# A change to a kernel

A Trainium2 kernel in raw Bass. Each change is traced through the code before it is run; then its result is given, and at the end why.

## The inputs

From the reference program:

~~~python
kernel_name = 'mk_conv_seq_d2_conv_nchw512_80eca2'
~~~

The reference program's inputs, by name, type and shape:

~~~text
x: float32 [8, 512, 32, 32]
L0_conv_Wq: float32 [512, 512]
L0_conv_bq: float32 [512]
L0_conv_Wk: float32 [512, 512]
L0_conv_bk: float32 [512]
L0_conv_Wv: float32 [512, 512]
L0_conv_bv: float32 [512]
L0_conv_Wo: float32 [512, 512]
L0_conv_bo: float32 [512]
L0_conv_gamma: float32 [512]
L0_conv_beta: float32 [512]
L1_conv_gamma: float32 [512]
L1_conv_beta: float32 [512]
L1_conv_w_qkv: float32 [1536, 512]
L1_conv_b_qkv: float32 [1536]
L1_conv_w_proj: float32 [512, 512]
L1_conv_b_proj: float32 [512]
~~~

## The kernel

This version passes the check below. Parts that the changes do not touch are left out, as marked.

~~~python
from contextlib import ExitStack
import numpy as np
import concourse.bass as bass
from concourse import mybir
F32 = mybir.dt.float32
F32R = mybir.dt.float32r
BF16 = mybir.dt.bfloat16
ALU = mybir.AluOpType
ACT = mybir.ActivationFunctionType
AX_X = mybir.AxisListType.X
B, C, N = 8, 512, 1024
P = 128
HEADS = 8
D = C // HEADS
CT = C // P
NT = N // P
HALF = 512
NH = N // HALF
# ... lines 19 to 24 stand in the diff
class Arena:
    def __init__(self, tensor, size):
        self.tensor, self.size, self.at = tensor, size, 0
    def take(self, *shape):
        n = int(np.prod(shape))
        assert self.at + n <= self.size, (self.at, n, self.size)
        view = self.tensor[:, self.at:self.at + n]
        self.at += n
        if len(shape) > 1:
            names = "abcdef"[:len(shape)]
            view = view.rearrange(f"p ({' '.join(names)}) -> p {' '.join(names)}",
                                  **dict(zip(names[1:], shape[1:])))
        return view
def f(ap):
    return ap.bitcast(F32)
def build(nc, x, wq_t, wv_t, wk, wo_t, bq0, bv0, bk0, bo0, gamma0, beta0, gamma1, beta1, w1, bqkv1, bproj1, out):
    y_dram = nc.dram_tensor("y_dram", [B, C, N], F32).ap()
    w1_dram = nc.dram_tensor("w1_dram", [GRAN, P, 2, CT, P], F32R).ap()
    x_v = x.rearrange("b (j p) n -> b p j n", p=P)
    y_v = y_dram.rearrange("b (j p) n -> b p j n", p=P)
# ... lines 45 to 49 left out
    with ExitStack() as ctx:
        def sb(name, shape, dt):
            return ctx.enter_context(nc.sbuf_tensor(name, shape, dt))
        def sem(name):
            return ctx.enter_context(nc.semaphore(name))
        R_SIZE, A_SIZE = 152 * 256, 50 * 256
        r_all = sb("r_all", [P, R_SIZE], F32R)
        a_all = sb("a_all", [P, A_SIZE], F32)
# ... lines 58 to 70 stand in the diff
        stats = a0.take(CT, B * NH, 6)
        group_avg = a0.take(P)
        w32 = y32.rearrange("p a j n -> p a (j n)").rearrange("p a (j m) -> p a j m", j=CT)
# ... lines 74 to 76 left out
        xn = r1.take(2, CT, N)
        q_a = r1.take(2, 2, N)
        k_a = r1.take(2, 2, N)
        k_b = r1.take(2, 2, N)
        q_b = r1.take(2, N)
        hid = r1.take(2, CT, N)
        v_t = a1.take(NT, C)
# ... lines 84 to 93 stand in the diff
        ones64 = s.take(D)
        max2 = s.take(2, NT, NH)
        max_cols = s.take(4, 32)
# ... lines 97 to 100 left out
        gn_in = s.take(CT, B)
        gn_mean = s.take(CT, B)
        x1_mean = s.take(CT, B)
# ... lines 104 to 113 stand in the diff
            return psum[i // 2][:, i % 2, :]
        w_loaded = [sem("w_loaded0"), sem("w_loaded1")]
        consts_loaded = sem("consts_loaded")
        x_loaded = [sem(f"x_loaded{h}") for h in range(NH)]
        y_stored = [sem(f"y_stored{h}") for h in range(NH)]
        w_hi_done = sem("w_hi_done")
        w_lo_done = sem("w_lo_done")
        consts_ready = sem("consts_ready")
        dve_step = sem("dve_step")
        pool_step = sem("pool_step")
        x_hi_done = sem("x_hi_done")
        x_lo_done = sem("x_lo_done")
        ring_full = sem("ring_full")
# ... lines 127 to 133 stand in the diff
        c_ready = sem("c_ready")
        y_full = sem("y_full")
        y_ready = sem("y_ready")
# ... lines 137 to 142 left out
        gn_averaged = sem("gn_averaged")
        norm_ready = sem("norm_ready")
        var_ready = sem("var_ready")
# ... lines 146 to 151 stand in the diff
        xn_lo_done = sem("xn_lo_done")
        work_full = sem("work_full")
        work_free = sem("work_free")
# ... lines 155 to 164 left out
        hid_hi_done = sem("hid_hi_done")
        hid_lo_done = sem("hid_lo_done")
        res_loaded = sem("res_loaded")
# ... lines 168 to 175 stand in the diff
        QK, SMAX, SUMS = 2 * NH, 2 * NT * NH, NH
        WORK0 = QK + SMAX + 1 + NT
        WORK = PAIRS * (QK + SMAX + 1 + SUMS) + NT + CT * NH
# ... lines 179 to 182 left out
        def sums_used(b, p, last):
            if p == 0:
                return b * WORK + (WORK0 - CT * NH - (NT - 5))
            return b * WORK + (WORK0 + p * (NEXT + SUMS) + (0 if last and p == PAIRS - 1 else QK // 2))
        def proj_used(b, t, last):
# ... lines 188 to 194 left out
        ONE = 1
        class Tally:
# ... lines 197 to 200 left out
            def next(self):
                self.n += 1
                return self.base + self.n, bank(6 + self.n % 2)
            def upto(self, n=0):
# ... lines 205 to 215 stand in the diff
                sp.dma_start(to, of).then_inc(consts_loaded, 16)
            for to, of in ((bo_c, bo0), (bk_c, bk0), (g0_c, gamma0), (b0_c, beta0), (g1_c, gamma1), (b1_c, beta1),
                           (bp_c, bproj1), (bqkv_c, bqkv1)):
                with nc.allow_non_contiguous_dma(reason="a bias column, 2 KB in all"):
                    sp.dma_start(to, column(of)).then_inc(consts_loaded, 16)
# ... lines 221 to 241 stand in the diff
            def load_stream(slot, first):
                sp.dma_start(f(w_s[:, slot].rearrange("p g a j m -> p g (a j m)")), pieces(first, 2)).then_inc(ws_loaded[slot], 16)
            def load_y(b, us_):
                for u in us_:
                    if u >= 2:
                        sp.wait_ge(xn_lo_done, b * NH * CT + u - 1)
# ... lines 248 to 256 stand in the diff
                sp.wait_ge(work_full, qk_used(b, 0))
                load_stream(0, 6)
                sp.wait_ge(work_full, qk_used(b, 1))
                load_stream(1, 10 if last else 0)
                if not last:
                    load_y(b + 1, range(2))
                if not last:
                    load_y(b + 1, range(2, NH * CT))
                sp.wait_ge(work_full, qk_used(b, 2))
                load_stream(0, 8)
                if not last:
                    sp.wait_ge(work_full, qk_used(b, 3))
                    load_stream(1, 10)
                sp.wait_ge(pv_done, ONE + (b + 1) * PAIRS * NT)
                sp.wait_ge(sum_step, ONE + (b + 1) * PAIRS * 2 * (NT - 1))
                sp.dma_start(res32, y_v[b]).then_inc(res_loaded, 16)
                for o in range(CT):
                    sp.wait_ge(work_free, proj_used(b, (o + 1) * NH, last))
# ... lines 275 to 283 left out
        def _(pool):
# ... lines 285 to 323 left out
            for h in range(2):
                pad = slice(D - h * D, 2 * D - h * D)
                pick = slice(D - h * D, D - h * D + NT)
                for to, value in ((q_b[pad, h], 0.0), (k_b[pad, 0, h], 0.0), (k_b[pad, 1, h], 0.0),
# ... lines 328 to 330 left out
                    pool.memset(f(to), value).then_inc(pads_ready, 1)
                    n += 1
            def batch1(b, last):
                for p in range(PAIRS):
                    for i in range(1, NT):
                        for h in range(2):
                            if i == 1 and h == 0:
                                pool.wait_ge(work_full, sums_used(b, p, last))
                            pool.wait_ge(probs_ready, ONE + b * PAIRS * 2 * NT + p * 2 * NT + 2 * i + h + 1)
                            pool.wait_ge(sum_step, ONE + b * PAIRS * 2 * (NT - 1) + p * 2 * (NT - 1) + 2 * (i - 1) + h)
                            pool.tensor_tensor(p_sum[:, h], probs[:, 0, h] if i == 1 else p_sum[:, h],
                                               probs[:, i % 2, h], ALU.add).then_inc(sum_step, 1)
            with pool.Fori(0, B - 1) as b:
                batch1(b, False)
# ... lines 345 to 379 stand in the diff
                    act.wait_ge(y_counted, b * NH * CT)
# ... lines 381 to 394 stand in the diff
                of_k, cols = i // 2, slice(i % 2 * HALF, (i % 2 + 1) * HALF)
                bias = bqkv_c[:, of_k * CT + pair:of_k * CT + pair + 1]
                to = (q_a, k_a)[of_k]
                for h in range(2):
                    rows_ = slice(h * D, h * D + D)
                    act.activation(to[rows_, par, h, cols], ps[rows_, :], ACT.Identity, bias=bias[rows_]).then_inc(qk_hi_done, 1)
                if of_k:
                    act.wait_ge(qk_hi_done, 2 * (count + i + 1))
                    for h in range(2):
                        rows_, others = slice(h * D, h * D + D), slice(D - h * D, 2 * D - h * D)
                        act.activation(k_a[others, par, h, cols], f(k_a[rows_, par, h, cols]), ACT.Copy).then_inc(k_twice, 1)
            def q_b_hi(par):
                for h in range(2):
                    rows_ = slice(h * D, h * D + D)
                    act.activation(q_b[rows_, h], f(q_a[rows_, par, h]), ACT.Copy).then_inc(q_b_ready, 1)
            def hid_hi(b, pair, h):
                cols = slice(h * HALF, (h + 1) * HALF)
                act.wait_ge(o_normed, ONE + b * PAIRS * NH + pair * NH + h + 1)
                act.activation(hid[:, HI, pair, cols], o32[:, cols], ACT.Identity,
                               bias=bqkv_c[:, 2 * CT + pair:2 * CT + pair + 1]).then_inc(hid_hi_done, 1)
            for i, (v, root) in enumerate(((bn_var, bn_scale), (gn_in, gn_tmp))):
                act.wait_ge(var_ready, i + 1)
                act.activation(root, v, ACT.Sqrt).then_inc(root_ready, 1)
            act.sem_inc(probs_ready, ONE)
# ... lines 419 to 425 stand in the diff
            def batch1(b, last):
                work.start(b)
                for p in range(PAIRS):
                    more = p < PAIRS - 1 or not last
# ... lines 430 to 434 left out
                    for i in range(NT):
                        for h in range(2):
                            act.wait_ge(scores_full, pairs * 2 * NT + 2 * i + h + 1)
                            if h == 0 and i >= 2:
                                act.wait_ge(pv_done, ONE + pairs * NT + i - 1)
                            if i >= 2:
                                act.wait_ge(sum_step, ONE + pairs * 2 * (NT - 1) + 2 * (max(i - 2, 1) - 1) + h + 1)
# ... lines 442 to 475 left out
                    act.wait_ge(hid_lo_done, ONE + pairs * NH)
                    act.wait_ge(pv_done, ONE + (pairs + 1) * NT)
                    act.activation(o32, psum[2][:, :, :].rearrange("p a n -> p (a n)"), ACT.Copy).then_inc(o_ready, 1)
# ... lines 479 to 483 left out
                                   bias=res_bias[:, o:o + 1]).then_inc(res_scaled, 1)
            with act.Fori(0, B - 1) as b:
                batch1(b, False)
# ... lines 487 to 523 stand in the diff
                        dve.wait_ge(m_split, b * 2 * CT)
                    for e in range(2):
                        part = slice(e * D, e * D + D)
                        of = bank(g)[part, g % 2 * P + e * D:g % 2 * P + e * D + D]
                        dve.tensor_copy(ms[part, HI, g, part], of).then_inc(dve_step, 1)
                    dve.wait_ge(dve_step, b * STEPS + FIRST + 2 * g + 2)
                    for e in range(2):
                        part = slice(e * D, e * D + D)
                        of = bank(g)[part, g % 2 * P + e * D:g % 2 * P + e * D + D]
# ... lines 533 to 568 stand in the diff
                steps += 1
                ins.then_inc(dve_step, 1)
                dve.wait_ge(dve_step, steps)
            def invert(root, v, tmp):
                then(dve.reciprocal(root, root))
                then(dve.tensor_tensor(tmp, root, root, ALU.mult))
                then(dve.tensor_tensor(tmp, tmp, v, ALU.mult))
                then(dve.tensor_scalar(tmp, tmp, -0.5, 1.5, ALU.mult, ALU.add))
                then(dve.tensor_tensor(root, root, tmp, ALU.mult))
# ... lines 578 to 580 left out
            for j in range(CT):
                dve.bn_aggr(bn_mv[:, j], stats[:, j].rearrange("p a k -> p (a k)")).then_inc(dve_step, 1)
                for b in range(B):
                    dve.bn_aggr(mean_var[:, j, b], stats[:, j, b * NH:(b + 1) * NH].rearrange("p a k -> p (a k)")).then_inc(dve_step, 1)
            steps += CT * (B + 1)
            dve.wait_ge(dve_step, steps)
# ... lines 587 to 594 left out
            dve.tensor_tensor(x1_mean, x1_mean, wide(bn_bias), ALU.add).then_inc(gn_moved, 1)
# ... lines 596 to 600 left out
            then(dve.tensor_tensor(gn_in, mean_var[:, :, :, 1], wide(bn_scale), ALU.mult))
            then(dve.tensor_tensor(gn_in, gn_in, wide(bn_scale), ALU.mult))
            dve.tensor_tensor(gn_in, gn_in, gn_tmp, ALU.add).then_inc(gn_moved, 1)
            dve.wait_ge(gn_averaged, 2)
            dve.tensor_scalar(gn_in, bank(7)[:, 0:CT * B].rearrange("p (j b) -> p j b", b=B), EPS, None, ALU.add).then_inc(var_ready, 1)
            dve.wait_ge(root_ready, 2)
            invert(gn_tmp, gn_in, root_tmp.rearrange("p (j b) -> p j b", b=B))
            then(dve.tensor_tensor(gn_tmp, gn_tmp, wide(g1_c), ALU.mult))
            then(dve.tensor_tensor(xn_scale, gn_tmp, wide(bn_scale), ALU.mult))
            then(dve.tensor_tensor(xn_bias, wide(bn_bias), gn_mean, ALU.subtract))
            then(dve.tensor_tensor(xn_bias, xn_bias, gn_tmp, ALU.mult))
            then(dve.memset(max_cols, 0.0))
# ... lines 613 to 619 stand in the diff
                j, cols = u // NH, slice(u % NH * HALF, (u % NH + 1) * HALF)
                dve.wait_ge(xn_hi_done, b * NH * CT + u + 1)
                dve.tensor_tensor(xn[:, LO, j, cols], y_half[:, u % 2], f(xn[:, HI, j, cols]), ALU.subtract).then_inc(xn_lo_done, 1)
            def qk_lo(pair, par, i, count):
                n, ps = work.next()
                dve.wait_ge(qk_hi_done, 2 * (count + i + 1))
                of_k, cols = i // 2, slice(i % 2 * HALF, (i % 2 + 1) * HALF)
                bias = bqkv_c[:, of_k * CT + pair:of_k * CT + pair + 1]
                for h in range(2):
                    rows_, others = slice(h * D, h * D + D), slice(D - h * D, 2 * D - h * D)
                    to = k_b[rows_, par, h, cols] if of_k else q_a[others, par, h, cols]
                    ins = dve.scalar_tensor_tensor(out=to, in0=ps[rows_, :], scalar=bias[rows_],
# ... lines 632 to 634 left out
            def max_tile(t):
                n, ps = work.next()
                h, tile, half = t // (NT * NH), t // NH % NT, t % NH
# ... lines 638 to 642 left out
            def max_rows(pairs):
# ... lines 644 to 646 left out
                for h in range(2):
                    of = ps[32 * h:32 * h + NT, 0:P].unsqueeze(1).to_broadcast([NT, NT, P])
                    to = q_b[D - h * D:D - h * D + NT, h].rearrange("p (j t) -> p j t", j=NT)
                    ins = dve.tensor_tensor(to, of, mask[32 * h:32 * h + NT, :, :], ALU.mult)
                ins.then_inc(work_free, 1)
            def v_tile(b, i):
# ... lines 653 to 656 left out
                dve.tensor_copy(v_t[:, i], ps).then_inc(work_free, 1)
            def normalise(b, pair, h):
                n, ps = work.next()
                cols, halves = slice(h * HALF, (h + 1) * HALF), b * PAIRS * NH + pair * NH + h
                dve.wait_ge(work_full, n)
                dve.wait_ge(o_normed, ONE + halves)
                dve.reciprocal(recip, ps).then_inc(work_free, 1)
                if h == 0:
                    dve.wait_ge(o_ready, ONE + b * PAIRS + pair + 1)
                dve.wait_ge(work_free, n)
                dve.tensor_tensor(o32[:, cols], o32[:, cols], recip, ALU.mult).then_inc(o_normed, 1)
            def hid_lo(b, pair, h):
                cols = slice(h * HALF, (h + 1) * HALF)
                dve.wait_ge(hid_hi_done, b * PAIRS * NH + pair * NH + h + 1)
                dve.scalar_tensor_tensor(out=hid[:, LO, pair, cols], in0=o32[:, cols],
                                         scalar=bqkv_c[:, 2 * CT + pair:2 * CT + pair + 1],
                                         in1=f(hid[:, HI, pair, cols]), op0=ALU.add, op1=ALU.subtract).then_inc(hid_lo_done, 1)
            dve.sem_inc(hid_lo_done, ONE)
# ... lines 675 to 685 stand in the diff
                max_tile(t)
            max_join()
# ... lines 688 to 690 left out
            def batch1(b, last):
                work.start(b)
                for p in range(PAIRS):
                    more = p < PAIRS - 1 or not last
# ... lines 695 to 733 left out
                for t in range(CT * NH):
                    n, ps = work.next()
                    o, cols = t // NH, slice(t % NH * HALF, (t % NH + 1) * HALF)
                    dve.wait_ge(work_full, n)
                    dve.wait_ge(res_scaled, b * CT + o + 1)
                    dve.tensor_tensor(res32[:, o, cols], ps, res32[:, o, cols], ALU.add).then_inc(work_free, 1)
            with dve.Fori(0, B - 1) as b:
# ... lines 741 to 743 left out
        def _(pe):
            def product(to, pairs):
# ... lines 746 to 807 stand in the diff
                          start=True, stop=True).then_inc(gn_averaged, 1)
            work = Tally()
# ... lines 810 to 814 left out
            def qk_tile(slot, i):
                piece, cols = i // 2, slice(i % 2 * HALF, (i % 2 + 1) * HALF)
                product(next_tile(), [(w_s[:, slot, piece, w, j], xn[:, m, j, cols])
                                      for j in range(CT) for w, m in THREE]).then_inc(work_full, 1)
            def max_tile(par, t):
                h, tile, half = t // (NT * NH), t // NH % NT, t % NH
                pe.matmul(next_tile(), q_a[:, par, h, tile * P:(tile + 1) * P],
                          k_a[:, par, h, half * HALF:(half + 1) * HALF], start=True, stop=True).then_inc(work_full, 1)
            def max_turn(pairs):
                pe.wait_ge(max_ready, pairs + 1)
                pe.transpose(next_tile()[:, 0:P], max_cols.rearrange("p h t -> p (h t)"), eye).then_inc(work_full, 1)
# ... lines 826 to 828 left out
            def scores(pairs, par, i, between):
                for h in range(2):
                    pe.wait_ge(probs_ready, ONE + pairs * 2 * NT + 2 * max(i - 1, 0) + (h + 1 if i else 0))
                    keys = slice(i * P, (i + 1) * P)
                    for first, (k, q) in ((True, (k_a[:, par, h, keys], q_a[:, par, h])), (False, (k_b[:, par, h, keys], q_b[:, h]))):
                        for half in range(NH):
                            last = pe.matmul(psum[h][:, half], k, q[:, half * HALF:(half + 1) * HALF], start=first, stop=not first)
# ... lines 836 to 838 left out
            def weigh(b, p, i, between):
# ... lines 840 to 843 left out
                for half in range(NH):
                    for h in range(2):
                        head = slice((2 * p + h) * D, (2 * p + h + 1) * D)
                        last = pe.matmul(psum[2][h * D:(h + 1) * D, half], v_t[:, i, head],
# ... lines 848 to 851 left out
            def sums(pairs, half):
                ps = next_tile()
                pe.wait_ge(sum_step, ONE + (pairs + 1) * 2 * (NT - 1))
                for h in range(2):
                    last = pe.matmul(ps[h * D:(h + 1) * D, :], ones64, p_sum[:, h, half * HALF:(half + 1) * HALF],
# ... lines 857 to 872 left out
            def batch1(b, last):
# ... lines 874 to 918 left out
                for t in range(CT * NH):
                    o, cols = t // NH, slice(t % NH * HALF, (t % NH + 1) * HALF)
# ... lines 921 to 958 left out
~~~

## The check

Each version is built for the chip and then run in the instruction-level simulator with its race detector on. The run must end, and the outputs must be finite and agree with the reference within bounds. A version can fail by a data race, a semaphore race, a deadlock, NaN or inf, wrong values, a read of memory that it has not written, or a refusal by the build. The simulator fills memory that was never written with NaN and refuses most reads of bytes that still belong to an earlier tile.

## Change 1, to the kernel above

~~~diff
--- before.py
+++ after.py
@@ -19,6 +19,7 @@
 GROUPS = 32
 GC = C // GROUPS
 EPS = 1e-5
+XT_SLOTS = 4
 GRAN = 16
 HI, LO = 0, 1
 THREE = ((HI, HI), (HI, LO), (LO, HI))
@@ -58,13 +59,15 @@
         r0, a0 = Arena(r_all, R_SIZE), Arena(a_all, A_SIZE)
         w_q, w_v, w_k, w_o = (r0.take(2, CT, C) for _ in range(4))
         xs = r0.take(2, CT, N)
-        ks, vs = r0.take(2, 2, C), r0.take(2, 2, C)
-        us, a_s = r0.take(2, CT, C), r0.take(2, CT, C)
+        xt = r0.take(XT_SLOTS, 2, C)
+        gs = us = r0.take(2, CT, C)
+        ts = a_s = r0.take(2, CT, C)
         ms = r0.take(2, CT, P)
         gran_s = r0.take(2, CT, P)
         x32 = a0.take(CT, N)
         y32 = a0.take(2, CT, HALF)
-        kv32 = a0.take(2, C)
+        stage32 = a0.take(2, C)
+        row2 = a0.take(C)
         bias_rows = a0.take(2, C)
         eye_wide = a0.take(C + C - P)
         gran32 = a0.take(CT, P)
@@ -84,10 +87,11 @@
         probs = a1.take(2, 2, N)
         res32 = probs.rearrange("p a h n -> p (a h) n")
         y_half = a1.take(2, HALF)
+        y_first = v_t.rearrange("p (j h) n -> p j (h n)", j=CT)
         p_sum = a1.take(2, N)
         o32 = a1.take(N)
         recip = a1.take(HALF)
-        SMALL = 720
+        SMALL = 724
         small = sb("small", [P, SMALL], F32)
         s = Arena(small, SMALL)
         eye = s.take(P)
@@ -104,10 +108,11 @@
         gn_tmp = s.take(CT, B)
         xn_scale, xn_bias = s.take(CT, B), s.take(CT, B)
         bn_scale, bn_bias, res_bias = s.take(CT), s.take(CT), s.take(CT)
-        c_sum, c_vec = s.take(CT), s.take(CT)
+        c_sum, c_vec, s_col = s.take(CT), s.take(CT), s.take(CT)
         bo_c, bk_c, g0_c, b0_c, g1_c, b1_c, bp_c = (s.take(CT) for _ in range(7))
         bqkv_c = s.take(3 * CT)
         bk_s = sb("bk_s", [P, CT, 2], F32R)
+        s_s = sb("s_s", [P, CT, 2], F32R)
         mask = sb("mask", [64, NT, P], BF16)
         psum = [ctx.enter_context(nc.psum_tensor(f"psum{i}", [P, 2, HALF], F32)) for i in range(4)]
         def bank(i):
@@ -127,7 +132,11 @@
         ring_free = sem("ring_free")
         hi_done = sem("hi_done")
         lo_done = sem("lo_done")
-        kv_used = sem("kv_used")
+        xt_used = sem("xt_used")
+        x_summed = sem("x_summed")
+        g_full = sem("g_full")
+        u_full = sem("u_full")
+        u_ready = sem("u_ready")
         m_full = sem("m_full")
         m_split = sem("m_split")
         c_full = sem("c_full")
@@ -146,6 +155,7 @@
         root_ready = sem("root_ready")
         wv1_loaded = sem("wv1_loaded")
         ws_loaded = [sem("ws_loaded0"), sem("ws_loaded1")]
+        y_first_loaded = sem("y_first_loaded")
         y_half_loaded = [sem("y_half_loaded0"), sem("y_half_loaded1")]
         xn_made = sem("xn_made")
         xn_hi_done = sem("xn_hi_done")
@@ -168,8 +178,9 @@
         res_scaled = sem("res_scaled")
         out_stored = [sem("out_stored0"), sem("out_stored1")]
         block = ctx.enter_context(nc.Block())
-        KV, U0, A0, RING0 = 2 * NT, 2 * NT, 2 * NT + CT, 2 * NT + 2 * CT
-        FREE0 = KV + CT
+        T0, U0, A0, RING0 = NT, NT + CT, NT + 2 * CT, NT + 3 * CT
+        G_S, T_S, U_S, A_S, SPLITS = NT, NT + CT, NT + 2 * CT, NT + 3 * CT, NT + 4 * CT
+        AHEAD = 3
         def ring_bank(t):
             return bank(4 + t % 4)
         PAIRS = CT
@@ -205,11 +216,11 @@
                 return self.base + self.n - n
         @block.sync
         def _(sp):
-            weights = (wq_t, wv_t, wk, wo_t)
+            for h in range(NH):
+                sp.dma_start(x32[:, :, h * HALF:(h + 1) * HALF], x_v[0, :, :, h * HALF:(h + 1) * HALF]).then_inc(x_loaded[h], 16)
+            weights = (wv_t, wq_t, wo_t, wk)
             for w in range(2):
                 sp.dma_start(w32[:, w], rows(weights[w])).then_inc(w_loaded[w], 16)
-            for h in range(NH):
-                sp.dma_start(x32[:, :, h * HALF:(h + 1) * HALF], x_v[0, :, :, h * HALF:(h + 1) * HALF]).then_inc(x_loaded[h], 16)
             for i, (to, of) in enumerate((
                     (bias_rows[:, 0], bq0.rearrange("(a n) -> a n", a=1).to_broadcast([P, C])),
                     (bias_rows[:, 1], bv0.rearrange("(a n) -> a n", a=1).to_broadcast([P, C])))):
@@ -221,21 +232,24 @@
             for w in range(2, 4):
                 sp.wait_ge(w_lo_done, w - 1)
                 sp.dma_start(w32[:, w % 2], rows(weights[w])).then_inc(w_loaded[w % 2], 16)
-            with sp.Fori(0, B - 1) as b:
-                for h in range(NH):
-                    sp.wait_ge(x_lo_done, b * NH + h + 1)
-                    cols = slice(h * HALF, (h + 1) * HALF)
-                    sp.dma_start(x32[:, :, cols], x_v[b + 1, :, :, cols]).then_inc(x_loaded[h], 16)
+            def store_y(b):
                 for h in range(NH):
                     sp.wait_ge(y_ready, b * NH * CT + (h + 1) * CT)
                     sp.dma_start(y_v[b, :, :, h * HALF:(h + 1) * HALF], y32[:, h]).then_inc(y_stored[h], 16)
+            def x_free(b):
+                sp.wait_ge(x_lo_done, (b + 1) * CT)
+                sp.wait_ge(ring_full, b * RING0 + NT)
+            with sp.Fori(0, B - 1) as b:
+                x_free(b)
+                for h in range(NH):
+                    cols = slice(h * HALF, (h + 1) * HALF)
+                    sp.dma_start(x32[:, :, cols], x_v[b + 1, :, :, cols]).then_inc(x_loaded[h], 16)
+                store_y(b)
+            x_free(B - 1)
             for h in range(NH):
-                sp.wait_ge(y_ready, (B - 1) * NH * CT + (h + 1) * CT)
-                sp.dma_start(y_v[B - 1, :, :, h * HALF:(h + 1) * HALF], y32[:, h]).then_inc(y_stored[h], 16)
-            for h in range(NH):
-                sp.wait_ge(y_stored[h], 16 * B)
-            for half in out_stored:
-                sp.sem_inc(half, ONE)
+                sp.wait_ge(y_stored[h], 16 * (B - 1))
+            sp.dma_start(y_first, y_v[0]).then_inc(y_first_loaded, 16)
+            sp.wait_ge(m_full, B * CT)
             sp.wait_ge(gran_stored, GRAN * 16)
             def pieces(first, n):
                 return f(w1_dram[first:first + n].rearrange("g p a j m -> p g (a j m)"))
@@ -248,9 +262,13 @@
                     src = y_v[b, :, u // NH, u % NH * HALF:(u % NH + 1) * HALF]
                     sp.dma_start(y_half[:, u % 2], src).then_inc(y_half_loaded[u % 2], 16)
             load_stream(1, 0)
-            load_y(0, range(NH * CT))
             sp.dma_start(f(w_v1.rearrange("p g a j m -> p g (a j m)")), pieces(3 * CT, CT)).then_inc(wv1_loaded, 16)
             load_stream(0, 2)
+            store_y(B - 1)
+            for h in range(NH):
+                sp.wait_ge(y_stored[h], 16 * B)
+            for half in out_stored:
+                sp.sem_inc(half, ONE)
             sp.wait_ge(work_full, QK)
             load_stream(1, 4)
             def batch1(b, last):
@@ -345,35 +363,44 @@
             batch1(B - 1, True)
         @block.scalar
         def _(act):
-            for w, to in enumerate((w_q, w_v)):
-                act.wait_ge(w_loaded[w], 16)
-                act.activation(to[:, HI], w32[:, w], ACT.Copy).then_inc(w_hi_done, 1)
-            def later_weights():
-                for w, to in ((2, w_k), (3, w_o)):
-                    act.wait_ge(w_loaded[w % 2], 32)
-                    act.activation(to[:, HI], w32[:, w % 2], ACT.Copy).then_inc(w_hi_done, 1)
-            def batch(b, first):
-                for h in range(NH):
-                    cols = slice(h * HALF, (h + 1) * HALF)
-                    act.wait_ge(x_loaded[h], b * 16 + 16)
-                    if not first:
-                        act.wait_ge(y_full, b * NH * CT - CT * (NH - 1 - h))
-                    act.activation(xs[:, HI, :, cols], x32[:, :, cols], ACT.Copy).then_inc(x_hi_done, 1)
+            def hi(to, of):
+                act.activation(to, of, ACT.Copy).then_inc(hi_done, 1)
+            def w_hi(w):
+                act.wait_ge(w_loaded[w % 2], 16 * (w // 2 + 1))
+                act.activation((w_v, w_q, w_o, w_k)[w][:, HI], w32[:, w % 2], ACT.Copy).then_inc(w_hi_done, 1)
+            def xt_hi(b, n, first=False):
+                act.wait_ge(ring_full, b * RING0 + n + 1)
+                if not first or n >= XT_SLOTS:
+                    act.wait_ge(xt_used, b * NT + n - XT_SLOTS + 1)
+                hi(xt[:, n % XT_SLOTS, HI], ring_bank(n))
+            def batch(b, first, last):
+                for n in range(0 if first else AHEAD, NT):
+                    xt_hi(b, n, first)
+                    if 3 <= n < 3 + CT:
+                        if n == 3:
+                            for h in range(NH):
+                                act.wait_ge(x_loaded[h], b * 16 + 16)
+                            if not first:
+                                act.wait_ge(y_full, b * NH * CT)
+                        act.activation(xs[:, HI, n - 3], x32[:, n - 3], ACT.Copy).then_inc(x_hi_done, 1)
+                    if first and n in (3, 5):
+                        w_hi(n // 2 - 1)
+                for g in range(CT):
+                    act.wait_ge(g_full, b * CT + g + 1)
+                    hi(gs[:, HI, g], bank(g))
                 if first:
-                    later_weights()
-                for t in range(KV):
-                    act.wait_ge(ring_free, b * FREE0 + t + 1)
-                    if t // 2 < 2:
-                        act.wait_ge(m_full, b * CT)
-                    else:
-                        act.wait_ge(kv_used, b * (NT - 1) + t // 2 - 1)
-                    act.activation((ks, vs)[t % 2][:, t // 2 % 2, HI], kv32[:, t % 2], ACT.Copy).then_inc(hi_done, 1)
+                    w_hi(2)
+                for o in range(CT):
+                    act.wait_ge(ring_free, b * 2 * CT + o + 1)
+                    hi(ts[:, HI, o], stage32[:, o % 2])
+                if first:
+                    w_hi(3)
                 for g in range(CT):
                     act.wait_ge(ring_full, b * RING0 + U0 + g + 1)
-                    act.activation(us[:, HI, g], ring_bank(U0 + g), ACT.Copy).then_inc(hi_done, 1)
+                    hi(us[:, HI, g], ring_bank(U0 + g))
                 for g in range(CT):
-                    act.wait_ge(ring_free, b * FREE0 + KV + g + 1)
-                    act.activation(a_s[:, HI, g], kv32[:, g % 2], ACT.Copy).then_inc(hi_done, 1)
+                    act.wait_ge(ring_free, b * 2 * CT + CT + g + 1)
+                    hi(a_s[:, HI, g], stage32[:, g % 2])
                 act.wait_ge(c_ready, b + 1)
                 for h in range(NH):
                     act.wait_ge(y_stored[h], b * 16)
@@ -381,14 +408,19 @@
                     for o in range(CT):
                         act.wait_ge(y_full, b * NH * CT + h * CT + o + 1)
                         act.activation(y32[:, h, o], bank(o), ACT.Identity, bias=c_vec[:, o:o + 1]).then_inc(y_ready, 1)
-            batch(0, True)
-            with act.Fori(1, B) as b:
-                batch(b, False)
+                    if h == 0 and not last:
+                        for n in range(AHEAD):
+                            xt_hi(b + 1, n)
+            batch(0, True, False)
+            with act.Fori(1, B - 1) as b:
+                batch(b, False, False)
+            batch(B - 1, False, True)
             work = Tally()
-            def norm_half(b, u):
+            def norm_half(b, u, first=False):
                 j, cols = u // NH, slice(u % NH * HALF, (u % NH + 1) * HALF)
                 act.wait_ge(xn_made, b * NH * CT + u + 1)
-                act.activation(xn[:, HI, j, cols], y_half[:, u % 2], ACT.Copy).then_inc(xn_hi_done, 1)
+                of = y_first[:, j, cols] if first else y_half[:, u % 2]
+                act.activation(xn[:, HI, j, cols], of, ACT.Copy).then_inc(xn_hi_done, 1)
             def qk_hi(b, pair, par, i, count):
                 n, ps = work.next()
                 act.wait_ge(work_full, n)
@@ -419,7 +451,7 @@
             act.sem_inc(o_ready, ONE)
             act.wait_ge(norm_ready, 1)
             for u in range(NH * CT):
-                norm_half(0, u)
+                norm_half(0, u, True)
             for i in range(QK):
                 qk_hi(0, 0, 0, i, 0)
             q_b_hi(0)
@@ -487,37 +519,62 @@
             batch1(B - 1, True)
         @block.vector
         def _(dve):
-            def split_w(w, to):
+            def split_w(w):
+                to = (w_v, w_q, w_o, w_k)[w]
                 dve.wait_ge(w_hi_done, w + 1)
                 dve.tensor_tensor(to[:, LO], w32[:, w % 2], f(to[:, HI]), ALU.subtract).then_inc(w_lo_done, 1)
-            split_w(0, w_q)
-            split_w(1, w_v)
-            dve.wait_ge(consts_loaded, 10 * 16)
-            dve.tensor_copy(bk_s[:, :, HI], bk_c).then_inc(dve_step, 1)
-            dve.wait_ge(dve_step, 1)
-            dve.tensor_tensor(bk_s[:, :, LO], bk_c, f(bk_s[:, :, HI]), ALU.subtract).then_inc(dve_step, 1)
             dve.wait_ge(consts_ready, 1)
-            FIRST, STEPS = 2, 4 * CT // 2 + 1
-            def batch(b, first):
-                for h in range(NH):
-                    cols = slice(h * HALF, (h + 1) * HALF)
-                    dve.wait_ge(x_hi_done, b * NH + h + 1)
-                    dve.tensor_tensor(xs[:, LO, :, cols], x32[:, :, cols], f(xs[:, HI, :, cols]),
-                                      ALU.subtract).then_inc(x_lo_done, 1)
+            FIRST, STEPS = 2, 2 * CT + 1
+            def lo(to, of, hi_part):
+                dve.tensor_tensor(to, of, f(hi_part), ALU.subtract).then_inc(lo_done, 1)
+            def xt_lo(b, n):
+                dve.wait_ge(hi_done, b * SPLITS + n + 1)
+                to = xt[:, n % XT_SLOTS]
+                lo(to[:, LO], ring_bank(n), to[:, HI])
+            def batch(b, first, last):
+                for n in range(0 if first else AHEAD, NT):
+                    xt_lo(b, n)
+                    j = n - 3
+                    if 0 <= j < CT:
+                        if j == 0:
+                            dve.wait_ge(x_summed, b * (CT + 2))
+                            for h in range(NH):
+                                dve.wait_ge(x_loaded[h], b * 16 + 16)
+                        dve.reduce_sum(s_col[:, j:j + 1], x32[:, j], AX_X).then_inc(x_summed, 1)
+                        dve.wait_ge(x_hi_done, b * CT + j + 1)
+                        dve.tensor_tensor(xs[:, LO, j], x32[:, j], f(xs[:, HI, j]), ALU.subtract).then_inc(x_lo_done, 1)
+                    if first and n in (3, 5):
+                        split_w(n // 2 - 1)
+                dve.wait_ge(x_summed, b * (CT + 2) + CT)
+                dve.tensor_copy(s_s[:, :, HI], s_col).then_inc(x_summed, 1)
+                dve.wait_ge(x_summed, b * (CT + 2) + CT + 1)
+                dve.tensor_tensor(s_s[:, :, LO], s_col, f(s_s[:, :, HI]), ALU.subtract).then_inc(x_summed, 1)
+                for g in range(CT):
+                    dve.wait_ge(hi_done, b * SPLITS + G_S + g + 1)
+                    lo(gs[:, LO, g], bank(g), gs[:, HI, g])
                 if first:
-                    split_w(2, w_k)
-                    split_w(3, w_o)
-                def kv_lo(t):
-                    dve.wait_ge(hi_done, b * RING0 + t + 1)
-                    to = (ks, vs)[t % 2][:, t // 2 % 2]
-                    dve.tensor_tensor(to[:, LO], kv32[:, t % 2], f(to[:, HI]), ALU.subtract).then_inc(lo_done, 1)
-                for t in range(KV):
-                    dve.wait_ge(ring_full, b * RING0 + t + 1)
-                    dve.wait_ge(lo_done, b * RING0 + max(0, t - 1))
-                    dve.tensor_tensor(kv32[:, t % 2], ring_bank(t), bias_rows[:, t % 2], ALU.add).then_inc(ring_free, 1)
-                    if t:
-                        kv_lo(t - 1)
-                kv_lo(KV - 1)
+                    split_w(2)
+                    dve.wait_ge(consts_loaded, 10 * 16)
+                    dve.tensor_copy(bk_s[:, :, HI], bk_c).then_inc(dve_step, 1)
+                    dve.wait_ge(dve_step, 1)
+                    dve.tensor_tensor(bk_s[:, :, LO], bk_c, f(bk_s[:, :, HI]), ALU.subtract).then_inc(dve_step, 1)
+                dve.wait_ge(u_full, 2 * b + 1)
+                dve.scalar_tensor_tensor(out=row2[0:2], in0=bias_rows[0:2, 1], scalar=N / 2, in1=bank(3)[0:2, :],
+                                         op0=ALU.mult, op1=ALU.add).then_inc(u_ready, 1)
+                def t_lo(o):
+                    dve.wait_ge(hi_done, b * SPLITS + T_S + o + 1)
+                    lo(ts[:, LO, o], stage32[:, o % 2], ts[:, HI, o])
+                for o in range(CT):
+                    dve.wait_ge(ring_full, b * RING0 + T0 + o + 1)
+                    if not first or o >= 2:
+                        dve.wait_ge(lo_done, b * SPLITS + (T_S + o - 1 if o >= 2 else 0))
+                    dve.scalar_tensor_tensor(out=stage32[:, o % 2], in0=bias_rows[:, 1], scalar=s_col[:, o:o + 1],
+                                             in1=ring_bank(T0 + o), op0=ALU.mult, op1=ALU.add).then_inc(ring_free, 1)
+                    if o:
+                        t_lo(o - 1)
+                t_lo(CT - 1)
+                if first:
+                    split_w(3)
                 for g in range(CT):
                     dve.wait_ge(m_full, b * CT + g + 1)
                     if g == 0:
@@ -533,36 +590,43 @@
                         dve.tensor_tensor(ms[part, LO, g, part], of, f(ms[part, HI, g, part]),
                                           ALU.subtract).then_inc(m_split, 1)
                 for g in range(CT):
-                    dve.wait_ge(hi_done, b * RING0 + U0 + g + 1)
-                    dve.tensor_tensor(us[:, LO, g], ring_bank(U0 + g), f(us[:, HI, g]), ALU.subtract).then_inc(lo_done, 1)
+                    dve.wait_ge(hi_done, b * SPLITS + U_S + g + 1)
+                    lo(us[:, LO, g], ring_bank(U0 + g), us[:, HI, g])
+                dve.wait_ge(u_full, 2 * b + 2)
+                dve.wait_ge(u_ready, 2 * b + 1)
+                dve.tensor_copy(row2[0:2], bank(3)[0:2, :]).then_inc(u_ready, 1)
                 def a_lo(g):
-                    dve.wait_ge(hi_done, b * RING0 + A0 + g + 1)
-                    dve.tensor_tensor(a_s[:, LO, g], kv32[:, g % 2], f(a_s[:, HI, g]), ALU.subtract).then_inc(lo_done, 1)
+                    dve.wait_ge(hi_done, b * SPLITS + A_S + g + 1)
+                    lo(a_s[:, LO, g], stage32[:, g % 2], a_s[:, HI, g])
                 for g in range(CT):
                     dve.wait_ge(ring_full, b * RING0 + A0 + g + 1)
-                    dve.wait_ge(lo_done, b * RING0 + A0 + max(0, g - 1))
-                    dve.tensor_tensor(kv32[:, g % 2], ring_bank(A0 + g), eye_wide[:, C - P - g * P:2 * C - P - g * P],
+                    dve.wait_ge(lo_done, b * SPLITS + A_S + max(0, g - 1))
+                    dve.tensor_tensor(stage32[:, g % 2], ring_bank(A0 + g), eye_wide[:, C - P - g * P:2 * C - P - g * P],
                                       ALU.add).then_inc(ring_free, 1)
                     if g:
                         a_lo(g - 1)
                 a_lo(CT - 1)
                 dve.wait_ge(c_full, b + 1)
                 dve.wait_ge(c_ready, b)
-                dve.reduce_sum(c_sum, bank(3)[:, 0:2 * CT].rearrange("p (o t) -> p o t", t=2), AX_X).then_inc(dve_step, 1)
+                dve.tensor_copy(c_sum, bank(2)[:, 0:2 * CT].rearrange("p (o t) -> p o t", t=2)[:, :, 0]).then_inc(dve_step, 1)
                 dve.wait_ge(dve_step, b * STEPS + FIRST + STEPS)
                 dve.wait_ge(y_ready, b * NH * CT)
                 dve.tensor_tensor(c_vec, c_sum, bo_c, ALU.add).then_inc(c_ready, 1)
                 for h in range(NH):
                     for o in range(CT):
                         dve.wait_ge(y_ready, b * NH * CT + h * CT + o + 1)
-                        if first:
-                            to = stats[:, o, h, :]
+                        if first or last:
+                            to = stats[:, o, b * NH + h, :]
                         else:
                             to = stats[:, o, bass.ds(b * NH + h, 1), :].rearrange("p a k -> p (a k)")
                         dve.bn_stats(to, y32[:, h, o]).then_inc(y_counted, 1)
-            batch(0, True)
-            with dve.Fori(1, B) as b:
-                batch(b, False)
+                    if h == 0 and not last:
+                        for n in range(AHEAD):
+                            xt_lo(b + 1, n)
+            batch(0, True, False)
+            with dve.Fori(1, B - 1) as b:
+                batch(b, False, False)
+            batch(B - 1, False, True)
             steps = FIRST + B * STEPS
             def then(ins):
                 nonlocal steps
@@ -613,7 +677,7 @@
             dve.tensor_tensor(xn_bias, xn_bias, wide(b1_c), ALU.add).then_inc(norm_ready, 1)
             work = Tally()
             def norm(b, u):
-                dve.wait_ge(y_half_loaded[u % 2], b * (NH * CT // 2 * 16) + (u // 2 + 1) * 16)
+                dve.wait_ge(y_half_loaded[u % 2], b * (NH * CT // 2 * 16) - NH * CT // 2 * 16 + (u // 2 + 1) * 16)
                 at = [v[:, u // NH, bass.ds(b, 1)] for v in (xn_scale, xn_bias)]
                 dve.tensor_scalar(y_half[:, u % 2], y_half[:, u % 2], at[0], at[1], ALU.mult, ALU.add).then_inc(xn_made, 1)
             def norm_lo(b, u):
@@ -675,11 +739,16 @@
             dve.sem_inc(o_normed, ONE)
             dve.wait_ge(pads_ready, 10)
             dve.wait_ge(norm_ready, 1)
-            norm(0, 0)
-            for u in range(1, NH * CT + 1):
+            dve.wait_ge(y_first_loaded, 16)
+            for u in range(NH * CT + 1):
                 if u < NH * CT:
-                    norm(0, u)
-                norm_lo(0, u - 1)
+                    j, cols = u // NH, slice(u % NH * HALF, (u % NH + 1) * HALF)
+                    dve.tensor_scalar(y_first[:, j, cols], y_first[:, j, cols], xn_scale[:, j, 0:1], xn_bias[:, j, 0:1],
+                                      ALU.mult, ALU.add).then_inc(xn_made, 1)
+                if u:
+                    j, cols = (u - 1) // NH, slice((u - 1) % NH * HALF, ((u - 1) % NH + 1) * HALF)
+                    dve.wait_ge(xn_hi_done, u)
+                    dve.tensor_tensor(xn[:, LO, j, cols], y_first[:, j, cols], f(xn[:, HI, j, cols]), ALU.subtract).then_inc(xn_lo_done, 1)
             for i in range(QK):
                 qk_lo(0, 0, i, 0)
             for t in range(SMAX):
@@ -746,62 +815,110 @@
                 for i, (w, m) in enumerate(pairs):
                     last = pe.matmul(to, w, m, start=(i == 0), stop=(i == len(pairs) - 1))
                 return last
-            def batch(b, first):
-                def m_products(n):
-                    pe.wait_ge(lo_done, b * RING0 + 2 * n + 2)
-                    if n == 0:
-                        pe.wait_ge(y_ready, b * NH * CT)
+            def transpose_x(b, n, first=False):
+                if n % (NT // NH) == 0:
+                    pe.wait_ge(x_loaded[n // (NT // NH)], b * 16 + 16)
+                if n >= 4:
+                    pe.wait_ge(lo_done, b * SPLITS + n - 3)
+                elif not first:
+                    pe.wait_ge(lo_done, b * SPLITS + n - 3)
+                for j in range(CT):
+                    last = pe.transpose(ring_bank(n)[:, j * P:(j + 1) * P], x32[:, j, n * P:(n + 1) * P], eye)
+                last.then_inc(ring_full, 1)
+            def four_tiles(to, split0, bank_free, stationary, moving, done):
+                def step(o, j):
+                    for i, (w, m) in enumerate(THREE):
+                        last = pe.matmul(to(o), stationary(w, j, o), moving(m, j), start=(j == 0 and i == 0),
+                                         stop=(j == CT - 1 and i == 2))
+                    return last
+                for j in range(2):
+                    pe.wait_ge(lo_done, split0 + j + 1)
+                    for o in range(CT):
+                        if j == 0 and bank_free:
+                            bank_free(o)
+                        step(o, j)
+                pe.wait_ge(lo_done, split0 + CT)
+                for o in range(CT):
+                    step(o, 2)
+                    step(o, 3).then_inc(done, 1)
+            def batch(b, first, last_batch):
+                def gram(n):
+                    pe.wait_ge(lo_done, b * SPLITS + n + 1)
+                    for g in range(CT):
+                        if n == 0 and not first:
+                            pe.wait_ge(y_ready, b * NH * CT - CT + g + 1)
+                        for i, (w, m) in enumerate(THREE):
+                            last = pe.matmul(bank(g), xt[:, n % XT_SLOTS, w, g * P:(g + 1) * P], xt[:, n % XT_SLOTS, m],
+                                             start=(n == 0 and i == 0), stop=(n == NT - 1 and i == 2))
+                        if n == NT - 1:
+                            last.then_inc(g_full, 1)
+                        elif g == CT - 1:
+                            last.then_inc(xt_used, 1)
+                if first:
+                    for n in range(AHEAD):
+                        transpose_x(b, n, first)
+                for n in range(NT):
+                    if n + AHEAD < NT:
+                        transpose_x(b, n + AHEAD, first)
+                    gram(n)
+                    if n == NT - 1:
+                        pe.sem_inc(xt_used, 1)
+                if first:
+                    pe.wait_ge(w_lo_done, 1)
+                pe.wait_ge(lo_done, b * SPLITS + NT)
+                four_tiles(lambda o: ring_bank(T0 + o), b * SPLITS + G_S, None,
+                           lambda w, j, o: gs[:, w, j, o * P:(o + 1) * P], lambda m, j: w_v[:, m, j], ring_full)
+                pe.wait_ge(x_summed, (b + 1) * (CT + 2))
+                product(bank(3)[0:2, :], [(s_s[:, j], w_v[:, m, j]) for j in range(CT) for m in (HI, LO)]).then_inc(u_full, 1)
+                if first:
+                    pe.wait_ge(w_lo_done, 2)
+                for o in range(CT):
+                    pe.wait_ge(lo_done, b * SPLITS + T_S + o + 1)
+                    if o == 0:
+                        pe.wait_ge(u_ready, 2 * b + 1)
                     for g in range(CT):
                         window = slice(g // 2 * 2 * P, (g // 2 + 1) * 2 * P)
-                        for i, (v, k) in enumerate(THREE):
-                            last = pe.matmul(bank(g)[:, 0:2 * P], vs[:, n % 2, v, g * P:(g + 1) * P],
-                                             ks[:, n % 2, k, window], start=(n == 0 and i == 0),
-                                             stop=(n == NT - 1 and i == 2))
-                        if n == NT - 1:
-                            last.then_inc(m_full, 1)
-                        elif g == CT - 1:
-                            last.then_inc(kv_used, 1)
-                if first:
-                    pe.wait_ge(w_lo_done, 2)
-                for n in range(NT):
-                    if n % (NT // NH) == 0:
-                        pe.wait_ge(x_lo_done, b * NH + n // (NT // NH) + 1)
-                    for which, w in enumerate((w_q, w_v)):
-                        t = 2 * n + which
-                        pe.wait_ge(ring_free, b * FREE0 + max(0, t - 3))
-                        product(ring_bank(t), [(xs[:, i, j, n * P:(n + 1) * P], w[:, k, j])
-                                               for j in range(CT) for i, k in THREE]).then_inc(ring_full, 1)
-                    if n:
-                        m_products(n - 1)
-                m_products(NT - 1)
+                        for i, (t, w) in enumerate(THREE):
+                            pe.matmul(bank(g)[:, 0:2 * P], ts[:, t, o, g * P:(g + 1) * P], w_q[:, w, o, window],
+                                      start=(o == 0 and i == 0), stop=False)
+                        if o == CT - 1:
+                            pe.matmul(bank(g)[:, 0:2 * P], row2[0:2, g * P:(g + 1) * P], bias_rows[0:2, 0, window],
+                                      start=False, stop=True).then_inc(m_full, 1)
                 if first:
                     pe.wait_ge(w_lo_done, 4)
                 for g in range(CT):
                     pe.wait_ge(m_split, b * 2 * CT + 2 * g + 2)
-                    if g == 0:
-                        pe.wait_ge(ring_free, b * FREE0 + KV)
                     product(ring_bank(U0 + g), [(ms[:, i, g], w_o[:, k, g]) for i, k in THREE]).then_inc(ring_full, 1)
-                pe.wait_ge(lo_done, b * RING0 + U0 + CT)
-                for g in range(CT):
-                    product(ring_bank(A0 + g), [(w_k[:, i, j, g * P:(g + 1) * P], us[:, k, j])
-                                                for j in range(CT) for i, k in THREE]).then_inc(ring_full, 1)
+                for j in range(CT):
+                    pe.wait_ge(lo_done, b * SPLITS + U_S + j + 1)
+                    for m in (HI, LO):
+                        last = pe.matmul(bank(3)[0:2, :], bk_s[:, j], us[:, m, j], start=(j == 0 and m == HI),
+                                         stop=(j == CT - 1 and m == LO))
+                last.then_inc(u_full, 1)
+                four_tiles(lambda o: ring_bank(A0 + o), b * SPLITS + U_S, None,
+                           lambda w, j, o: w_k[:, w, j, o * P:(o + 1) * P], lambda m, j: us[:, m, j], ring_full)
+                pe.wait_ge(u_ready, 2 * b + 2)
                 for o in range(CT):
-                    last = product(bank(3)[:, 2 * o:2 * o + 2], [(us[:, i, j, o * P:(o + 1) * P], bk_s[:, j])
-                                                                 for j in range(CT) for i in (HI, LO)])
+                    last = pe.matmul(bank(2)[:, 2 * o:2 * o + 2], row2[0:2, o * P:(o + 1) * P], ones64[0:2, 0:2],
+                                     start=True, stop=True)
                 last.then_inc(c_full, 1)
-                pe.wait_ge(lo_done, b * RING0 + RING0)
-                for h in range(NH):
-                    for o in range(CT):
-                        i = h * CT + o
-                        if i == 3:
-                            pe.wait_ge(c_ready, b + 1)
-                        if i >= CT:
-                            pe.wait_ge(y_ready, b * NH * CT + i - CT + 1)
-                        product(bank(o), [(a_s[:, w, j, o * P:(o + 1) * P], xs[:, m, j, h * HALF:(h + 1) * HALF])
-                                          for j in range(CT) for w, m in THREE]).then_inc(y_full, 1)
-            batch(0, True)
-            with pe.Fori(1, B) as b:
-                batch(b, False)
+                def c_read(o):
+                    if o == 2:
+                        pe.wait_ge(c_ready, b + 1)
+                four_tiles(bank, b * SPLITS + A_S, c_read, lambda w, j, o: a_s[:, w, j, o * P:(o + 1) * P],
+                           lambda m, j: xs[:, m, j, 0:HALF], y_full)
+                if not last_batch:
+                    for n in range(AHEAD):
+                        transpose_x(b + 1, n)
+                for o in range(CT):
+                    pe.wait_ge(y_ready, b * NH * CT + o + 1)
+                    product(bank(o), [(a_s[:, w, j, o * P:(o + 1) * P], xs[:, m, j, HALF:N])
+                                      for j in range(CT) for w, m in THREE]).then_inc(y_full, 1)
+            pe.wait_ge(consts_ready, 1)
+            batch(0, True, False)
+            with pe.Fori(1, B - 1) as b:
+                batch(b, False, False)
+            batch(B - 1, False, True)
             for i, of in enumerate((x1_mean, gn_in)):
                 pe.wait_ge(gn_moved, i + 1)
                 pe.matmul(bank(6 + i)[:, 0:CT * B], group_avg, of.rearrange("p j b -> p (j b)"),
~~~

### Trace

Constants: NT=8, CT=4, NH=2, B=8.

1. Hunks in order.
- XT_SLOTS=4.
- Arenas: xt replaces ks/vs; gs=us and ts=a_s alias; stage32 replaces kv32; row2 is new.
- y_first is a view of v_t. SMALL becomes 724, with s_col and s_s added.
- Semaphores xt_used, x_summed, g_full, u_full, u_ready and y_first_loaded; constants RING0=20, SPLITS=24, AHEAD=3.
- SP: x first, weight order wv,wq,wo,wk, x_free, store_y, an early y_first load, a later last store.
- ACT, DVE and PE: the Gram path (x transposes, G, T, M, U, A, Y) with three transposes run ahead into the next batch.
- Phase 2: batch 0 is normalised from y_first, and the y_half_loaded counts shift by 64.

2. Space. r0: 16384 weights + 8192 xs + 4096 xt + 4096 gs + 4096 ts + 1024 ms + 1024 gran = 38912, exactly R_SIZE. a0: 4096+4096+1024+512+1024+896+512+384+128 = 12672, within 12800. SBUF in visible bytes: 155648+51200+2896+32+32+2048 = 211856, under about 212,800. Four more elements of `small` match s_col.

3. Algebra. M must be Wv^T G Wq + bv (s^T Wq) + (Wv^T s + N bv) bq^T. `stage32` = T + s·bv gives the first two terms through ts. The K=2 matmul sums two rows of row2: row 0 holds s_hi·Wv, row 1 s_lo·Wv, and each adds bv·N/2, so the sum carries N·bv. That is right. For c, row2 holds bk_hi·us and bk_lo·us; ones64[0:2,0:2] sums them into both columns, and c_sum takes column 0. Right again. Weight tuples agree on SP, ACT and DVE; PE waits w_lo_done 1 for w_v, 2 for w_q, 4 for w_o and w_k.

4. Ring banks 4..7 for transposes. Transpose n=4 writes bank 4 and waits lo_done b*24+1, which is xt_lo(0), itself behind hi_done. n=7 waits b*24+4, xt_lo(3). Run-ahead n=0 of b+1 waits (b+1)*24-3, and PE has already waited for all A splits in four_tiles. T tiles (8..11) wait lo_done +8. U tiles (12..15) follow m_split, later than T's reads. A tiles (16..19) pass no bank_free: could tile 3 overwrite bank 7 while U's last split reads it? The bk_s loop before it waits `U_S + j + 1` up to j=3, so all U reads are finished.

5. xt slots. xt_used gains 7 from grams plus one sem_inc, 8 a batch. n=4 in batch 0 waits 1: gram 0. n=7 waits 4. The sem_inc sits on PE's sequencer and could fire before gram 7 completes. Could slot 3 then be overwritten early at n=3 of batch 1? `xt_hi` waits first for ring_full 24, an increment of a transpose issued after those grams. The Trainium skill's TensorE page says matmuls complete in program order, so the slot is free. Run-ahead n=0..2 is covered by the same ring_full wait. Within a batch, gram(7) needs xt_lo(7), which needs xt_used 4, so the sem_inc cannot stand in for the first four increments.

6. Banks 0..3. G's first write to bank g in b≥1 waits y_ready b*8-4+g+1, the second-half read. Bank 3 row pair: the u product follows the wait on all G splits; DVE reads, increments u_ready to 2b+1, and PE waits before M. The second pair follows all m_split waits. c goes to bank 2, whose M reads have finished. Y writes bank 2 only after c_ready, and bank 3 after u_ready 2b+2. Interleaved groups in four_tiles and M occupy separate banks, so no start flag clears another open group.

7. Counts on DVE. dve_step: 8 HI copies + 1 c_sum = 9 = STEPS, after FIRST=2. x_summed: 4+1+1 = CT+2. hi_done and lo_done: 8+4+4+4+4 = 24. ring_full: 8+12 = 20. ring_free: 8 per batch, and ACT waits b*8+o+1, then b*8+4+g+1. u_full and u_ready are 2 per batch. stage32 slot o%2 at o=2 waits T_S+1, t_lo(0). s_col is read by T after the x_summed wait.

8. x32 lifetime. Readers are the transposes, reduce_sum, ACT's hi copy and DVE's lo. x_free waits x_lo_done (b+1)*4 and ring_full b*20+8. ACT's hi precedes lo by x_hi_done, and reduce_sum precedes lo on DVE's FIFO. The next xs HI write waits y_full b*8. PE reads xs without x_lo_done, but waits on later lo_done increments of the same engine.

9. Deadlock check at the run-ahead. PE's transposes of b+1 wait x_loaded; SP loads that after x_free(b), before store_y(b), so it does not need the current y. ACT finishes y h=0, takes three xt_hi, then h=1; DVE does bn_stats h=0, three xt_lo, then h=1. PE's second half needs only y_ready of h=0. No cycle. In batch 0, w_hi(2) waits w_loaded[0] 32, which needs w_lo_done 1 from n=3; w_hi(3) needs 2 from n=5.

10. y_first occupies a0's first 4096, the bytes of x32. SP has waited x_free(7) and y_stored 16*7 on both halves with just seven stores issued, so y_v[0] has landed. w_s and w_v1 are taken in left-out lines; the 8192 elements before xn match w_q and w_v, whose last reads are M and the u product, closed by m_full 32. The last store still ends before out_stored is raised. y32 alias w32: ACT's first y32 write follows c_ready, after split_w(3).

11. Phase 2. ACT waits xn_made u+1 and DVE waits xn_hi_done u, eight each as before. For b=1, norm waits 64-64+16=16, the first load now made. load_y(1) into stage32's bytes comes long after phase 1.

12. Operands. row2, bias_rows and ones64 are F32 on both sides; s_s and bk_s pair with F32R, two columns. K=2 starts at partition 0. bias_rows reaches PE through u_ready, after consts_loaded 160. DVE instructions take one PSUM tensor input. An F32 matmul closes an F32R group; the Trainium skill does not say this is barred, and PSUM accumulation is fp32.

13. ones64 and eye are written in left-out Pool lines. PE now waits consts_ready; whether ones64 is filled before that is not visible. The Pool pad memsets' opening wait is also unseen.

14. Weighing: no printed line fails. The riskiest new access is reuse of xt slots across batches with a bare sem_inc, closed by `act.wait_ge(ring_full, b * RING0 + n + 1)`; next is ones64 read early. The forecast is that the version passes.

Verdict before the run: it passes the check (chance of passing: 80 in 100).

### Result

The version passed the check.

## Why change 1 passed

A near version failed with a data race:

~~~text
RaceCondition: Single-core race (core 0)
READ(a_all) without proper synchronization with prior op WRITE(a_all) that updates x_loaded1 to 16, but this READ only waited on x_loaded1 >= 0. The prior op is SDMA packets on HWDGE queue of SP (qSPDynamicHW) engines 0,1,2,3,4,5,6,7,8,9,10,11,12,13,14,15 (#1 on engine 0).
Prior Instruction I-53 :  SP DMACopy out=[dt.float32@a_all_set+512:[[12800, 128], [1024, 4], [1, 512]]] in=[dt.float32@x_set+512:[[1024, 128], [131072, 4], [1, 512]]] queue=qSPDynamicHW mode=Copy oob_is_err=True cce_op=AluOpType.bypass single_packet=False ant_dge_precooked=True  update:S[x_loaded1]+=16
[cut]
~~~

From that version to this one:

~~~diff
--- before.py
+++ after.py
@@ -378,6 +378,9 @@
                     xt_hi(b, n, first)
                     if 3 <= n < 3 + CT:
-                        if n == 3 and not first:
-                            act.wait_ge(y_full, b * NH * CT)
+                        if n == 3:
+                            for h in range(NH):
+                                act.wait_ge(x_loaded[h], b * 16 + 16)
+                            if not first:
+                                act.wait_ge(y_full, b * NH * CT)
                         act.activation(xs[:, HI, n - 3], x32[:, n - 3], ACT.Copy).then_inc(x_hi_done, 1)
                     if first and n in (3, 5):
@@ -536,7 +539,6 @@
                         if j == 0:
                             dve.wait_ge(x_summed, b * (CT + 2))
-                            if first:
-                                for h in range(NH):
-                                    dve.wait_ge(x_loaded[h], 16)
+                            for h in range(NH):
+                                dve.wait_ge(x_loaded[h], b * 16 + 16)
                         dve.reduce_sum(s_col[:, j:j + 1], x32[:, j], AX_X).then_inc(x_summed, 1)
                         dve.wait_ge(x_hi_done, b * CT + j + 1)
~~~

The easiest place to break was the first whole-width read of `x32`. At n=3, ACT's `ring_full` wait reaches 4, so transposes 0 to 3 are done. These read columns 0 to 511, and `transpose_x` waits for `x_loaded[1]` only at n=4. Yet ACT's copy of `x32[:, n - 3]` spans all 1024 columns.

What holds is the loop over both halves at n=3, `act.wait_ge(x_loaded[h], b * 16 + 16)`, and DVE's matching `dve.wait_ge(x_loaded[h], b * 16 + 16)` ahead of `reduce_sum`.

The near version's ACT had no such wait. Its message names I-53, the SP load of columns 512 to 1023, raising `x_loaded1` to 16, and a read that "only waited on x_loaded1 >= 0". The message does not print the reader. It is likely ACT's first copy to `xs[:, HI, 0]`, since DVE did wait for 16 in batch 0 there.

In later batches the near DVE lacked the wait too, so `reduce_sum` could run with only half 0 ordered (not run).

The rule comes from the message and the DMA page: data has landed only at that DMA's full count, so a wait on the other half's semaphore orders nothing here.

On a chip. No chip run of this version is shown, and a pass in the simulator leaves that open.

The trace in hindsight. The forecast rested on a broad trace, but the place the near version broke was not examined. Step 8 listed the readers of `x32` and closed only its reuse, through `x_lo_done` and `ring_full`; the load-to-read waits on ACT and DVE were not quoted. Step 9 used `x_loaded` only for deadlock. The pass settles, for the simulator, step 12's F32 matmul closing an F32R group and step 13's doubts on `ones64` and the pads. Steps 10 and 13 leaned on left-out lines.

To carry over. When a load is split over two semaphores and its readers are reordered, check that each reader spanning both halves waits for both. A chain through a consumer of the first half covers only that half.
